# A change to a kernel

A Trainium2 kernel in raw Bass for eight cores. Each change is traced through the code before it is run; then its result is given, and at the end why.

## The inputs

From the reference program:

~~~python
kernel_name = 'mk_rec_standalone_d1_rec_r8_338394'
_drawn_inputs = setup_inputs
def setup_inputs(seed: int=0):
    np.random.seed(seed)
    _w = jnp.asarray
    def _rec_inputs():
        import jax
        import jax.numpy as jnp
        _rk = jax.random.key(seed)
        r_dense_features = -0.000520686 + 1.00062 * jax.random.normal(jax.random.fold_in(_rk, 1), (2048, 512), jnp.float32)
        r_sparse_features = jax.random.randint(jax.random.fold_in(_rk, 2), (26, 2048, 50), 0, 12500, jnp.int32)
        return (r_dense_features, r_sparse_features)
    r_dense_features, r_sparse_features = _rec_inputs()
    def _L0_rec_setup():
        import jax, jax.numpy as jnp
        import numpy as np
        NUM_TABLES = 26
        NUM_EMB = 12500
        EMB_DIM = 64
        DENSE_DIM = 512
        BATCH = 512
        BAG = 50
        HIDDEN_OUT = 512
        def _mlp(x, w1, b1, w2, b2):
            h = jax.nn.relu(x @ w1.T + b1)
            return jax.nn.relu(h @ w2.T + b2)
        key = jax.random.key(seed)
        ks = jax.random.split(key, 12)
        dense_features = jax.random.normal(ks[0], (BATCH, DENSE_DIM), dtype=jnp.float32)
        sparse_features = jax.random.randint(ks[1], (NUM_TABLES, BATCH, BAG), 0, NUM_EMB, dtype=jnp.int64)
        emb_tables = jax.random.normal(ks[2], (NUM_TABLES, NUM_EMB, EMB_DIM), dtype=jnp.float32) * 0.01
        d_w1 = jax.random.normal(ks[3], (DENSE_DIM, DENSE_DIM), dtype=jnp.float32) * (1.0 / np.sqrt(DENSE_DIM))
        d_b1 = jnp.zeros((DENSE_DIM,), dtype=jnp.float32)
        d_w2 = jax.random.normal(ks[4], (EMB_DIM, DENSE_DIM), dtype=jnp.float32) * (1.0 / np.sqrt(DENSE_DIM))
        d_b2 = jnp.zeros((EMB_DIM,), dtype=jnp.float32)
        feat_dim = EMB_DIM * NUM_TABLES + EMB_DIM
        o_w1 = jax.random.normal(ks[5], (HIDDEN_OUT, feat_dim), dtype=jnp.float32) * (1.0 / np.sqrt(feat_dim))
        o_b1 = jnp.zeros((HIDDEN_OUT,), dtype=jnp.float32)
        o_w2 = jax.random.normal(ks[6], (1, HIDDEN_OUT), dtype=jnp.float32) * (1.0 / np.sqrt(HIDDEN_OUT))
        o_b2 = jnp.zeros((1,), dtype=jnp.float32)
        return dict(dense_features=dense_features, sparse_features=sparse_features, emb_tables=emb_tables, d_w1=d_w1, d_b1=d_b1, d_w2=d_w2, d_b2=d_b2, o_w1=o_w1, o_b1=o_b1, o_w2=o_w2, o_b2=o_b2)
    _L0_rec_all = _L0_rec_setup()
    _L0_rec_in = {k: v for k, v in _L0_rec_all.items() if k in ('emb_tables', 'd_w1', 'd_b1', 'd_w2', 'd_b2', 'o_w1', 'o_b1', 'o_w2', 'o_b2')}
    del _L0_rec_all
    return {'r_dense_features': r_dense_features, 'r_sparse_features': r_sparse_features, 'L0_rec_emb_tables': _L0_rec_in['emb_tables'], 'L0_rec_d_w1': _L0_rec_in['d_w1'], 'L0_rec_d_b1': _L0_rec_in['d_b1'], 'L0_rec_d_w2': _L0_rec_in['d_w2'], 'L0_rec_d_b2': _L0_rec_in['d_b2'], 'L0_rec_o_w1': _L0_rec_in['o_w1'], 'L0_rec_o_b1': _L0_rec_in['o_b1'], 'L0_rec_o_w2': _L0_rec_in['o_w2'], 'L0_rec_o_b2': _L0_rec_in['o_b2']}
def setup_inputs(seed=0):
    import zlib
    import numpy as np
    out = dict(_drawn_inputs(seed))
    spreads = {'L0_rec_d_b1': (0.0, 0.1), 'L0_rec_d_b2': (0.0, 0.1), 'L0_rec_o_b1': (0.0, 0.1)}
    factors = {}
    for name, (base, spread) in spreads.items():
        noise = np.random.default_rng([zlib.crc32(name.encode()), seed]).standard_normal(out[name].shape)
        drawn = base * np.exp(spread * noise) if base else spread * noise
        out[name] = jnp.asarray(drawn.astype(out[name].dtype))
    for name, factor in factors.items():
        out[name] = (out[name] * factor).astype(out[name].dtype)
    return out
~~~

## The kernel

This version passes the check below.

~~~python
from contextlib import ExitStack
import numpy as np
import concourse.bass as bass
import concourse.mybir as mybir
P = 128
ALU = mybir.AluOpType
ACT = mybir.ActivationFunctionType
AXX = mybir.AxisListType.X
F32 = mybir.dt.float32
F32R = mybir.dt.float32r
BF16 = mybir.dt.bfloat16
U8 = mybir.dt.uint8
U16 = mybir.dt.uint16
I32 = mybir.dt.int32
CORES = 8
NT, NV, D = 26, 12500, 64
ROWS, BAG = 2048, 50
DI, HID = 512, 512
NB = ROWS // CORES
UNITS = NB // P
GATHERED = 3
NS = NT - GATHERED
LOW = -(-NV // P)
NVP = P * LOW
BL = 14
BLOCKS = LOW // BL
PLANES = 2
ROW_BLOCK = 7
ROW_BLOCKS = LOW // ROW_BLOCK
PAIRS = NB // 2
HALF = 64
IDX_ROWS = HALF + BAG
K1 = IDX_ROWS + 1
ONES = float(np.uint32(0x3F803F80).view(np.float32))
SHIFTS = float(np.uint32(0x4B004B00).view(np.float32))
PAD = 1 << 14
SECOND = 256.0
CP = 8
CC = 2 * CP
CHUNKS = PAIRS // CP
IDX_TABLES = 2
STRIDE = 128
SLOTS = 2
HALF_CHUNKS = 2
HPAIRS = HALF_CHUNKS * CP
ROUNDS = CHUNKS // HALF_CHUNKS
HIGHS = 4
LOWS = 3
PIECES = ((0, 2), (2, 4), (4, 7))
DENSE_PIECE = 2
RING = 3
LATE = 1
ACT_LEAD = 4
DVE_LEAD = 1
HIGH_LEAD = 1
DENSE_STEPS = (3, 4, 5, 6, 8)
GATHERS = GATHERED * UNITS
GROUP = 5
GROUPS = BAG // GROUP
GROUP_RING = 6
ADDS = GROUPS - 1
ADD_ROUNDS = 2
UNIT_STEPS = CHUNKS // 2
TURN_STEP = 2
W_RING = 2
assert LOW == BLOCKS * BL == ROW_BLOCKS * ROW_BLOCK and NB % P == 0 and 2 * D == P and BL == 2 * ROW_BLOCK \
    and LOW <= STRIDE and ROW_BLOCKS == CHUNKS - 2 and BAG % GROUP == 0 \
    and HIGHS == LOWS + HIGH_LEAD
GATHERS = GATHERED * UNITS
IDX_LOADS = -(-NS // IDX_TABLES)
COUNTED_STEPS = NS * CHUNKS
STEPS = COUNTED_STEPS + LATE + ROW_BLOCKS + 1
def place(k):
    return (k + ROW_BLOCKS) % CHUNKS
def block_due(n):
    t, b = divmod(n, BLOCKS)
    return CHUNKS * (t + 1) + LATE + BL // ROW_BLOCK * b
def unit_step(g):
    return UNIT_STEPS * (2 * (NS - 1) * (g + 1) // GATHERS)
def schedule():
    features = {}
    for t in range(NS - 1):
        features["counted", t] = CHUNKS * (t + 2)
    features["counted", NS - 1] = STEPS - 1
    for g in range(GATHERS):
        features["gathered", g] = unit_step(g) + TURN_STEP + 4
    return features, sorted(features, key=features.get)
def build():
    nc = bass.Bass("TRN2", target_bir_lowering=False)
    def dram(name, shape, dt=F32, kind="ExternalInput"):
        return nc.dram_tensor(name, shape, dt, kind=kind).ap()
    tables = dram("tables", [NT, NVP, D])
    pair_idx = dram("pair_idx", [IDX_LOADS, IDX_ROWS, IDX_TABLES, PAIRS], I32)
    bag_idx_in = dram("bag_idx", [P, GATHERS * BAG], I32)
    dense_t = dram("dense_t", [DI, NB])
    dw1_t = dram("dw1_t", [DI, DI])
    dw2_t = dram("dw2_t", [DI, D])
    db1 = dram("db1", [P, DI // P])
    db2 = dram("db2", [D, 1])
    ow1_first = dram("ow1_first", [D + 1, HID])
    ow1_counted = dram("ow1_counted", [NS, P, HID])
    ow1_gathered = dram("ow1_gathered", [GATHERED * D, HID])
    ow2_in = dram("ow2", [P, HID])
    ob2_in = dram("ob2", [P, 1])
    out = dram("out", [NB, 1], kind="ExternalOutput")
    with ExitStack() as ctx:
        def sb(name, shape, dt):
            return ctx.enter_context(nc.sbuf_tensor(name, shape, dt))
        def sem(name):
            return ctx.enter_context(nc.semaphore(name))
        raw = sb("raw", [P, BLOCKS, BL, D], F32)
        planes = sb("planes", [P, RING, BL, PLANES, D], F32)
        counts = sb("counts", [P, CHUNKS, ROW_BLOCK, CHUNKS, CC], F32)
        hot_high = sb("hot_high", [P, HIGHS, HPAIRS // 2, P, 2], BF16)
        hot_low = sb("hot_low", [P, LOWS, HPAIRS // 2, LOW, 2], BF16)
        idx = sb("idx", [P, IDX_TABLES, PAIRS], I32)
        high = sb("high", [P, 2, PAIRS], U16)
        low = sb("low", [P, 2, PAIRS], U16)
        iota = sb("iota", [P, P, 2], U16)
        ident = sb("ident", [P, P], F32)
        feat_t = sb("feat_t", [P, W_RING, NB], F32)
        w1 = sb("w1", [P, W_RING, HID], F32)
        w_ends = sb("w_ends", [P, HID], F32)
        bag_idx = sb("bag_idx_sb", [P, GATHERS * BAG], I32)
        rows_in = sb("rows_in", [P, GROUP_RING, GROUP * D], F32)
        bag_part = sb("bag_part", [P, GROUP * D], F32)
        base = rows_in[:, :, :].rearrange("p r d -> p (r d)")[:, 0:GATHERS * BAG].bitcast(I32)
        dense_out = sb("dense_out", [D + 1, NB], F32)
        b1 = sb("b1", [P, DI // P], F32)
        b2 = sb("b2", [D, 1], F32)
        ob2 = sb("ob2_sb", [P, 1], F32)
        y = sb("y", [P, UNITS], F32)
        slots = ctx.enter_context(nc.psum_tensor("slots", [P, SLOTS, CP * STRIDE], F32))
        hidden = [ctx.enter_context(nc.psum_tensor(f"hidden{k}", [P, 512], F32)) for k in range(UNITS)]
        acc = ctx.enter_context(nc.psum_tensor("acc", [P, 512], F32))
        turned = ctx.enter_context(nc.psum_tensor("turned", [P, 512], F32))
        consts_set = sem("consts_set")
        iota_ready = sem("iota_ready")
        ident_ready = sem("ident_ready")
        tails_set = sem("tails_set")
        idx_loaded = sem("idx_loaded")
        digits_set = sem("digits_set")
        piece_loaded = [sem(f"piece_loaded{i}") for i in range(len(PIECES))]
        block_rounded = sem("block_rounded")
        block_split = sem("block_split")
        hots_set = sem("hots_set")
        weighted_second = sem("weighted_second")
        slot_filled = sem("slot_filled")
        slot_emptied = sem("slot_emptied")
        rows_summed = sem("rows_summed")
        sums_copied = sem("sums_copied")
        gathered_summed = sem("gathered_summed")
        gathered_copied = sem("gathered_copied")
        bag_idx_loaded = sem("bag_idx_loaded")
        base_set = sem("base_set")
        rows_ready = sem("rows_ready")
        group_landed = [sem(f"group_landed{i}") for i in range(GROUP_RING)]
        group_added = sem("group_added")
        dense_loaded = sem("dense_loaded")
        dense_product = sem("dense_product")
        dense_done = sem("dense_done")
        ones_set = sem("ones_set")
        w_loaded = [sem(f"w_loaded{i}") for i in range(W_RING)]
        first_w_loaded = sem("first_w_loaded")
        last_w_loaded = sem("last_w_loaded")
        first_hidden_added = sem("first_hidden_added")
        hidden_added = sem("hidden_added")
        hidden_ready = sem("hidden_ready")
        final_step = sem("final_step")
        y_stored = sem("y_stored")
        dense_words = raw[:, PIECES[DENSE_PIECE][0]:PIECES[DENSE_PIECE][1], :, :].rearrange("p r l d -> p (r l d)")
        dw1 = dense_words[:, 0:4 * DI].rearrange("p (b o) -> p b o", b=4)
        dw2 = dense_words[:, 4 * DI:4 * DI + 4 * D].rearrange("p (b o) -> p b o", b=4)
        x_t = w1[:, :, :].rearrange("p a o -> p (a o)").rearrange("p (b n) -> p b n", b=4)
        dense_hid = [feat_t[:, 0, :], feat_t[:, 1, :], w_ends[:, 0:NB], w_ends[:, NB:2 * NB]]
        weighted = hot_high[:, :, :, :, :].rearrange("p a b c e -> p (a b c e)").bitcast(F32)[:, 0:UNITS * HID] \
            .rearrange("p (k o) -> p k o", k=UNITS)
        block = ctx.enter_context(nc.Block())
        BLOCKS_ALL = NS * BLOCKS
        features, order = schedule()
        place_of = {f: n for n, f in enumerate(order)}
        def stored(t, k):
            if t % 2 == 0:
                return counts[:, 0:ROW_BLOCKS, :, place(k), :]
            return counts[:, place(k), :, 0:ROW_BLOCKS, :].rearrange("p r a n -> p a r n")
        def counted_row(t, a, r):
            return counts[:, a, r, :, :] if t % 2 == 0 else counts[:, :, r, a, :]
        def feature_rows(f):
            return PLANES * D if f[0] == "counted" else D
        def hidden_step(f, k):
            if f[0] == "gathered":
                return features[f] if f[1] % UNITS == k else None
            return min(features[f] + k, STEPS - 1)
        gathered_bank = turned[0:D, 0:P]
        @block.sync
        def _(sp):
            def load_idx(i):
                if i >= 1:
                    sp.wait_ge(digits_set, 2 * IDX_TABLES * i)
                sp.dma_start(idx[0:IDX_ROWS, :, :], pair_idx[i]).then_inc(idx_loaded, 16)
            def load_piece(t, j):
                first, end = PIECES[j]
                if t >= 1:
                    sp.wait_ge(block_split, BLOCKS * (t - 1) + end)
                elif j == DENSE_PIECE:
                    sp.wait_ge(dense_product, 5)
                sp.dma_start(raw[:, first:end, :, :],
                             tables[t].rearrange("(p l) d -> p l d", l=LOW)[:, first * BL:end * BL, :]) \
                  .then_inc(piece_loaded[j], 16)
            def load_weights(n):
                if n >= W_RING:
                    sp.wait_ge(hidden_added, n - W_RING + 1)
                kind, i = order[n]
                rows = feature_rows(order[n])
                src = ow1_counted[i] if kind == "counted" else ow1_gathered[D * (i // UNITS):D * (i // UNITS + 1), :]
                sp.dma_start(w1[0:rows, n % W_RING, :], src).then_inc(w_loaded[n % W_RING], 16)
            def freed(t, j):
                return block_due(BLOCKS * (t - 1) + PIECES[j][1] - 1) - DVE_LEAD
            load_idx(0)
            sp.wait_ge(dense_loaded, 16 * 5)
            weights = 0
            for t in range(NS):
                for j in range(len(PIECES)):
                    while weights < len(order) and t >= 1 and \
                            (weights < W_RING or features[order[weights - W_RING]] + 2 < freed(t, j)):
                        load_weights(weights)
                        weights += 1
                    load_piece(t, j)
                    if (t, j) == (0, DENSE_PIECE):
                        sp.dma_start(w_ends[0:D + 1, :], ow1_first).then_inc(first_w_loaded, 16)
                        sp.dma_start(ob2[:, :], ob2_in).then_inc(last_w_loaded, 16)
                if t % IDX_TABLES == 0 and t // IDX_TABLES + 1 < IDX_LOADS:
                    load_idx(t // IDX_TABLES + 1)
                if t == 1:
                    sp.wait_ge(first_hidden_added, 1)
                    sp.dma_start(w_ends[:, :], ow2_in).then_inc(last_w_loaded, 16)
            for n in range(weights, len(order)):
                load_weights(n)
            sp.wait_ge(final_step, 2 * UNITS + 1)
            sp.dma_start(out.rearrange("(k p) a -> p (k a)", p=P), y[:, :], allow_slow_non_contiguous=True) \
              .then_inc(y_stored, 16)
            sp.wait_ge(y_stored, 16)
        @block.gpsimd
        def _(pool):
            pool.iota(iota[:, :, :], pattern=[[1, P], [0, 2]], base=0, channel_multiplier=0).then_inc(iota_ready, 1)
            pool.dma_start(bag_idx[:, :], bag_idx_in).then_inc(bag_idx_loaded, 16)
            pool.wait_ge(iota_ready, 1)
            tails = hot_high[96:P, :, :, :, :].rearrange("p a b c e -> p a (b c e)").bitcast(F32)
            for i in range(HIGHS):
                pool.memset(tails[:, i, :], ONES).then_inc(tails_set, 1)
                pool.wait_ge(tails_set, i + 1)
            pool.memset(dense_out[D:D + 1, :], 1.0).then_inc(ones_set, 1)
            pool.wait_ge(ones_set, 1)
            pool.memset(ident[:, :], 0.0).then_inc(consts_set, 1)
            pool.wait_ge(consts_set, 1)
            pool.affine_select(out=ident[:, :], in_=ident[:, :], compare_op=ALU.not_equal, fill=1.0,
                               base=0, pattern=[[-1, P]], channel_multiplier=1).then_inc(ident_ready, 1)
            pool.wait_ge(ident_ready, 1)
            pool.iota(base.rearrange("p (t n) -> p t n", t=GATHERED), pattern=[[NVP, GATHERED], [0, UNITS * BAG]],
                      base=NS * NVP, channel_multiplier=0).then_inc(base_set, 1)
            pool.wait_ge(base_set, 1)
            pool.wait_ge(bag_idx_loaded, 16)
            pool.tensor_tensor(bag_idx[:, :], bag_idx[:, :], base, ALU.add).then_inc(rows_ready, 1)
            pool.wait_ge(rows_ready, 1)
            all_rows = tables.rearrange("t v d -> (t v) d")
            for m in range(GATHERS * GROUPS):
                if m >= GROUP_RING:
                    g, k = divmod(m - GROUP_RING, GROUPS)
                    pool.wait_ge(group_added, ADDS * g + max(k, 1))
                for n in range(m * GROUP, (m + 1) * GROUP):
                    j = n % GROUP
                    pool.indirect_dma_start(rows_in[:, m % GROUP_RING, j * D:(j + 1) * D], None, all_rows,
                                            bass.IndirectOffsetOnAxis(ap=bag_idx[:, n:n + 1], axis=0)) \
                        .then_inc(group_landed[m % GROUP_RING], 16)
            for i in range(GROUP_RING):
                pool.wait_ge(group_landed[i], 16 * GROUP * len(range(i, GATHERS * GROUPS, GROUP_RING)))
        @block.tensor
        def _(pe):
            def count_chunk(step):
                r = step // HALF_CHUNKS
                if step % HALF_CHUNKS == 0:
                    pe.wait_ge(weighted_second, r + 1)
                if step >= SLOTS:
                    pe.wait_ge(slot_emptied, step - SLOTS + 1)
                for i in range(CP):
                    pair = CP * (step % HALF_CHUNKS) + i
                    last = pe.matmul(slots[:, step % SLOTS, i * STRIDE:i * STRIDE + LOW],
                                     hot_high[0:K1, r % HIGHS, pair // 2, :, pair % 2],
                                     hot_low[0:K1, r % LOWS, pair // 2, :, pair % 2], start=True, stop=True)
                last.then_inc(slot_filled, 1)
            def sum_rows(t, a):
                if a == 0 and t == NS - 1:
                    pe.wait_ge(slot_emptied, CHUNKS * (t + 1))
                if a == 0 and t >= 1:
                    pe.wait_ge(sums_copied, t)
                n = BLOCKS * t + a * ROW_BLOCK // BL
                if a * ROW_BLOCK % BL == 0:
                    pe.wait_ge(block_split, n + 1)
                for r in range(ROW_BLOCK):
                    row = a * ROW_BLOCK + r
                    mm = pe.matmul(acc[:, 0:NB], planes[:, n % RING, row % BL, :, :].rearrange("p s d -> p (s d)").bitcast(F32R),
                                   counted_row(t, a, r).bitcast(F32R), start=(row == 0), stop=(row == LOW - 1))
                mm.then_inc(rows_summed, 1)
            def dense_product_of(o):
                if o == 0:
                    pe.wait_ge(dense_loaded, 16 * 5)
                if o >= 2:
                    pe.wait_ge(dense_done, o - 1 if o < 4 else 4)
                for b in range(4):
                    if o < 4:
                        last = pe.matmul(hidden[o % 2][:, 0:NB], dw1[:, b, o * P:(o + 1) * P], x_t[:, b, :],
                                         start=(b == 0), stop=(b == 3))
                    else:
                        last = pe.matmul(hidden[0][0:D, 0:NB], dw2[:, b, :], dense_hid[b], start=(b == 0), stop=(b == 3))
                last.then_inc(dense_product, 1)
            def turn_gathered(g):
                if g == 0:
                    pe.wait_ge(ident_ready, 1)
                pe.wait_ge(group_added, ADDS * (g + 1))
                if g > 0:
                    pe.wait_ge(gathered_copied, g)
                for j in range(GROUP):
                    mm = pe.matmul(gathered_bank, bag_part[:, j * D:(j + 1) * D], ident[:, :],
                                   start=(j == 0), stop=(j == GROUP - 1))
                mm.then_inc(gathered_summed, 1)
            def add_hidden(f, k):
                n = place_of[f]
                rows = feature_rows(f)
                cols = slice(k * P, (k + 1) * P) if f[0] == "counted" else slice(0, P)
                if k == 0 or f[0] == "gathered":
                    pe.wait_ge(w_loaded[n % W_RING], 16 * (n // W_RING + 1))
                    if f[0] == "counted":
                        pe.wait_ge(sums_copied, f[1] + 1)
                    else:
                        pe.wait_ge(gathered_copied, f[1] + 1)
                mm = pe.matmul(hidden[k][:, :], feat_t[0:rows, n % W_RING, cols], w1[0:rows, n % W_RING, :],
                               start=False, stop=(n == len(order) - 1))
                if n == len(order) - 1:
                    mm.then_inc(hidden_ready, 1)
                elif k == UNITS - 1 or f[0] == "gathered":
                    mm.then_inc(hidden_added, 1)
            def first_hidden():
                pe.wait_ge(first_w_loaded, 16)
                pe.wait_ge(ones_set, 1)
                pe.wait_ge(dense_done, 5)
                for k in range(UNITS):
                    mm = pe.matmul(hidden[k][:, :], dense_out[:, k * P:(k + 1) * P], w_ends[0:D + 1, :], start=True, stop=False)
                mm.then_inc(first_hidden_added, 1)
            for step in range(STEPS):
                if step < COUNTED_STEPS:
                    count_chunk(step)
                if step in DENSE_STEPS:
                    dense_product_of(DENSE_STEPS.index(step))
                if step == DENSE_STEPS[4] + ROUNDS:
                    first_hidden()
                t, a = divmod(step - LATE, CHUNKS)
                if t >= 1 and a < ROW_BLOCKS:
                    sum_rows(t - 1, a)
                for g in range(GATHERS):
                    if step == unit_step(g) + TURN_STEP:
                        turn_gathered(g)
                for f in order:
                    for k in range(UNITS):
                        if hidden_step(f, k) == step:
                            add_hidden(f, k)
        @block.scalar
        def _(act):
            act.dma_start(x_t[:, :, :], dense_t.rearrange("(b p) n -> p b n", p=P)).then_inc(dense_loaded, 16)
            act.dma_start(dw1[:, :, :], dw1_t.rearrange("(b p) o -> p b o", p=P)).then_inc(dense_loaded, 16)
            act.dma_start(dw2[:, :, :], dw2_t.rearrange("(b p) o -> p b o", p=P)).then_inc(dense_loaded, 16)
            act.dma_start(b1[:, :], db1).then_inc(dense_loaded, 16)
            act.dma_start(b2[:, :], db2).then_inc(dense_loaded, 16)
            act.wait_ge(iota_ready, 1)
            act.activation(y[:, 0:1], iota[:, 0:1, 0], ACT.Copy)
            def dense_layer(o):
                act.wait_ge(dense_product, o + 1)
                if o < 4:
                    dst, src, bias = dense_hid[o], hidden[o % 2][:, 0:NB], b1[:, o:o + 1]
                else:
                    dst, src, bias = dense_out[0:D, :], hidden[0][0:D, 0:NB], b2[:, 0:1]
                act.activation(dst, src, ACT.Relu, bias=bias).then_inc(dense_done, 1)
            def round_block(n):
                t, b = divmod(n, BLOCKS)
                for j, (first, end) in enumerate(PIECES):
                    if b == first:
                        act.wait_ge(piece_loaded[j], 16 * (t + 1))
                if n >= RING:
                    act.wait_ge(rows_summed, BL // ROW_BLOCK * (n - RING + 1))
                act.activation(planes[:, n % RING, :, 0, :].bitcast(F32R), raw[:, n % BLOCKS, :, :], ACT.Copy) \
                    .then_inc(block_rounded, 1)
            def features_free(f):
                if place_of[f] >= W_RING:
                    act.wait_ge(hidden_added, place_of[f] - W_RING + 1)
            def copy_sums(t):
                act.wait_ge(rows_summed, ROW_BLOCKS * (t + 1))
                features_free(("counted", t))
                act.activation(feat_t[:, place_of["counted", t] % W_RING, :], acc[:, 0:NB], ACT.Copy) \
                    .then_inc(sums_copied, 1)
            def copy_gathered(g):
                act.wait_ge(gathered_summed, g + 1)
                features_free(("gathered", g))
                act.activation(feat_t[0:D, place_of["gathered", g] % W_RING, 0:P], gathered_bank, ACT.Copy) \
                    .then_inc(gathered_copied, 1)
            def take_counts(step):
                t, k = divmod(step, CHUNKS)
                assert place(k) >= ROW_BLOCKS or LATE + place(k) < k
                act.wait_ge(slot_filled, step + 1)
                src = slots[:, step % SLOTS, :].bitcast(U8).rearrange("p (i l s) -> p l i s", i=CP, s=4)[:, 0:LOW, :, 0:2] \
                    .rearrange("p (a r) i s -> p a r i s", r=ROW_BLOCK)
                act.activation(stored(t, k).bitcast(F32R).rearrange("p a r (i s) -> p a r i s", s=2), src, ACT.Copy) \
                    .then_inc(slot_emptied, 1)
            blocks = 0
            for i in range(COUNTED_STEPS):
                while blocks < BLOCKS_ALL and block_due(blocks) <= i + ACT_LEAD:
                    round_block(blocks)
                    blocks += 1
                take_counts(i)
                if i - 1 in DENSE_STEPS:
                    dense_layer(DENSE_STEPS.index(i - 1))
                if i % CHUNKS == LATE + ROW_BLOCKS and i >= CHUNKS:
                    copy_sums(i // CHUNKS - 1)
                for g in range(GATHERS):
                    if i == unit_step(g) + TURN_STEP + 2:
                        copy_gathered(g)
            for n in range(blocks, BLOCKS_ALL):
                round_block(n)
            copy_sums(NS - 1)
        @block.vector
        def _(dve):
            rows = slice(0, IDX_ROWS)
            def split_high(t):
                dve.wait_ge(idx_loaded, 16 * (t // IDX_TABLES + 1))
                dve.tensor_scalar(high[rows, t % 2, :], idx[rows, t % IDX_TABLES, :], 1.0 / LOW, -(LOW - 1) / (2 * LOW),
                                  ALU.mult, ALU.add).then_inc(digits_set, 1)
            def split_low(t):
                dve.wait_ge(digits_set, 2 * t + 1)
                dve.scalar_tensor_tensor(low[rows, t % 2, :], high[rows, t % 2, :], -float(LOW), idx[rows, t % IDX_TABLES, :],
                                         ALU.mult, ALU.add).then_inc(digits_set, 1)
            def compare(dst, size, digit, r):
                t, h = divmod(r, ROUNDS)
                shape = [IDX_ROWS, HPAIRS // 2, size, 2]
                a = iota[rows, 0:size, :].unsqueeze(1).to_broadcast(shape)
                b = digit[rows, t % 2, h * HPAIRS:(h + 1) * HPAIRS].rearrange("p (b e) -> p b e", e=2) \
                    .unsqueeze(2).to_broadcast(shape)
                return dve.tensor_tensor(dst, a, b, ALU.is_equal)
            def high_one_hots(r):
                if r % ROUNDS == 0:
                    dve.wait_ge(digits_set, 2 * (r // ROUNDS) + 1)
                compare(hot_high[rows, r % HIGHS, :, :, :], P, high, r).then_inc(hots_set, 1)
            def low_one_hots(r):
                if r % ROUNDS == 0:
                    dve.wait_ge(digits_set, 2 * (r // ROUNDS) + 2)
                compare(hot_low[rows, r % LOWS, :, :, :], LOW, low, r).then_inc(hots_set, 1)
            def weight_second(r, highs):
                second = hot_low[HALF:IDX_ROWS, r % LOWS, :, :, :].rearrange("p b l e -> p (b l e)")
                dve.wait_ge(hots_set, highs + r + 1)
                dve.tensor_scalar(second, second, SECOND, None, ALU.mult).then_inc(weighted_second, 1)
            def take_rest(n):
                dve.wait_ge(block_rounded, n + 1)
                dve.tensor_tensor(planes[:, n % RING, :, 1, :].bitcast(F32R), raw[:, n % BLOCKS, :, :], planes[:, n % RING, :, 0, :], ALU.subtract) \
                    .then_inc(block_split, 1)
            def add_group(g, k):
                m = GROUPS * g + k
                if k == 1:
                    dve.wait_ge(group_landed[(m - 1) % GROUP_RING], 16 * GROUP * ((m - 1) // GROUP_RING + 1))
                    if g > 0:
                        dve.wait_ge(gathered_summed, g)
                else:
                    dve.wait_ge(group_added, ADDS * g + k - 1)
                dve.wait_ge(group_landed[m % GROUP_RING], 16 * GROUP * (m // GROUP_RING + 1))
                before = rows_in[:, (m - 1) % GROUP_RING, :] if k == 1 else bag_part[:, :]
                dve.tensor_tensor(bag_part[:, :], before, rows_in[:, m % GROUP_RING, :], ALU.add).then_inc(group_added, 1)
            dve.memset(hot_low[96:P, :, :, :, :].rearrange("p a b l e -> p (a b l e)").bitcast(F32), SHIFTS)
            split_high(0)
            split_low(0)
            dve.wait_ge(iota_ready, 1)
            highs, blocks = 0, 0
            for r in range(NS * ROUNDS):
                t, i = divmod(r, ROUNDS)
                if i == 3 and t + 1 < NS:
                    split_high(t + 1)
                if r >= LOWS:
                    dve.wait_ge(slot_filled, HALF_CHUNKS * (r - LOWS + 1))
                while highs < NS * ROUNDS and highs <= r + min(r, HIGH_LEAD):
                    if highs < HIGHS:
                        dve.wait_ge(tails_set, highs + 1)
                    high_one_hots(highs)
                    highs += 1
                low_one_hots(r)
                if i == 3 and t + 1 < NS:
                    split_low(t + 1)
                while blocks < BLOCKS_ALL and block_due(blocks) <= HALF_CHUNKS * r + DVE_LEAD:
                    take_rest(blocks)
                    blocks += 1
                weight_second(r, highs)
                for g in range(GATHERS):
                    last = unit_step(g) // HALF_CHUNKS
                    for k in range(1, GROUPS):
                        if r == last - ADD_ROUNDS * (GROUPS - 1 - k):
                            add_group(g, k)
            for n in range(blocks, BLOCKS_ALL):
                take_rest(n)
            dve.wait_ge(last_w_loaded, 16 * 2)
            for k in range(UNITS):
                n = 2 * k
                dve.wait_ge(hidden_ready, k + 1)
                dve.scalar_tensor_tensor(weighted[:, k, :], hidden[k][:, :], 0.0, w_ends[:, :], ALU.max, ALU.mult) \
                    .then_inc(final_step, 1)
                dve.wait_ge(final_step, n + 1)
                dve.tensor_reduce(y[:, k:k + 1], weighted[:, k, :], AXX, ALU.add).then_inc(final_step, 1)
            dve.wait_ge(final_step, 2 * UNITS)
            dve.tensor_scalar(y[:, :], y[:, :], ob2[:, 0:1], 0.0, ALU.add, ALU.max).then_inc(final_step, 1)
    return nc
def kernel(r_dense_features, r_sparse_features, L0_rec_emb_tables, L0_rec_d_w1, L0_rec_d_b1, L0_rec_d_w2, L0_rec_d_b2,
           L0_rec_o_w1, L0_rec_o_b1, L0_rec_o_w2, L0_rec_o_b2):
    from concourse.bass_utils import run_bass_kernel_spmd
    def lay(a):
        return np.ascontiguousarray(np.asarray(a))
    dense, sparse = np.asarray(r_dense_features), np.asarray(r_sparse_features)
    tables = np.zeros((NT, NVP, D), np.float32)
    tables[:, :NV] = np.asarray(L0_rec_emb_tables)
    ow1_t = np.asarray(L0_rec_o_w1).T
    shared = {
        "tables": tables,
        "dw1_t": lay(np.asarray(L0_rec_d_w1).T),
        "dw2_t": lay(np.asarray(L0_rec_d_w2).T),
        "db1": lay(np.asarray(L0_rec_d_b1).reshape(DI // P, P).T),
        "db2": lay(np.asarray(L0_rec_d_b2).reshape(D, 1)),
        "ow1_first": lay(np.concatenate([ow1_t[:D], np.asarray(L0_rec_o_b1).reshape(1, HID)])),
        "ow1_counted": lay(np.concatenate([ow1_t[D:D + NS * D].reshape(NS, D, HID)] * PLANES, axis=1)),
        "ow1_gathered": lay(ow1_t[D + NS * D:]),
        "ow2": lay(np.repeat(np.asarray(L0_rec_o_w2).reshape(1, HID), P, axis=0)),
        "ob2": lay(np.repeat(np.asarray(L0_rec_o_b2).reshape(1, 1), P, axis=0)),
    }
    maps = []
    for c in range(CORES):
        mine = sparse[:, c * NB:(c + 1) * NB, :]
        order = np.concatenate([np.arange(CP * place(k), CP * (place(k) + 1)) for k in range(CHUNKS)])
        bags = mine[:NS].reshape(NS, PAIRS, 2, BAG)[:, order].transpose(2, 0, 3, 1)
        pair_idx = np.full((IDX_LOADS * IDX_TABLES, IDX_ROWS, PAIRS), PAD, np.int32)
        pair_idx[0:NS, 0:BAG] = bags[0]
        pair_idx[0:NS, HALF:IDX_ROWS] = bags[1]
        pair_idx = lay(pair_idx.reshape(IDX_LOADS, IDX_TABLES, IDX_ROWS, PAIRS).transpose(0, 2, 1, 3))
        bag_idx = mine[NS:].reshape(GATHERED, UNITS, P, BAG).transpose(2, 0, 1, 3).reshape(P, GATHERS * BAG)
        maps.append({**shared, "pair_idx": pair_idx, "bag_idx": lay(bag_idx),
                     "dense_t": lay(dense[c * NB:(c + 1) * NB].T)})
    res = run_bass_kernel_spmd(build(), maps, core_ids=list(range(CORES)))
    return np.concatenate([res.results[c]["out"] for c in range(CORES)], axis=0)
~~~

## The check

Each version is built for the chip and then run in the instruction-level simulator with its race detector on. The run must end, and the outputs must be finite and agree with the reference within bounds. A version can fail by a data race, a semaphore race, a deadlock, NaN or inf, wrong values, a read of memory that it has not written, or a refusal by the build. The simulator fills memory that was never written with NaN and refuses most reads of bytes that still belong to an earlier tile. The race detector takes semaphore waits and drains, with what follows from them, as order. Queue order serves between TensorE's matmuls and transposes, except in the row-tile case below; on another engine it does not order a compute instruction's write after an earlier compute instruction's read, whatever the distance. It also counts as data races, when nothing orders them, two engines on one PSUM bank and 32-partition quadrant, reads included; two matmuls from different row tiles of one tiling mode into one bank and quadrant; and two Pool instructions in which different Q7 cores both read or both write the same 16 partitions, the cores being counted from each operand's start partition. A wait on an engine's compute instruction covers its earlier compute instructions. Most reads of SBUF or PSUM bytes last written under another tensor's name are refused, padding included.

## Change 1, to the kernel above

~~~diff
--- before.py
+++ after.py
@@ -47,17 +47,18 @@
 HIGHS = 4
 LOWS = 3
 PIECES = ((0, 2), (2, 4), (4, 7))
-DENSE_PIECE = 2
 RING = 3
 LATE = 1
 ACT_LEAD = 4
 DVE_LEAD = 1
 HIGH_LEAD = 1
-DENSE_STEPS = (3, 4, 5, 6, 8)
+DENSE_FIRST = 4
+DENSE_LAST = DENSE_FIRST + 17
+FIRST_HIDDEN = DENSE_LAST + 6
 GATHERS = GATHERED * UNITS
 GROUP = 5
 GROUPS = BAG // GROUP
-GROUP_RING = 6
+GROUP_RING = 7
 ADDS = GROUPS - 1
 ADD_ROUNDS = 2
 UNIT_STEPS = CHUNKS // 2
@@ -76,7 +77,7 @@
     t, b = divmod(n, BLOCKS)
     return CHUNKS * (t + 1) + LATE + BL // ROW_BLOCK * b
 def unit_step(g):
-    return UNIT_STEPS * (2 * (NS - 1) * (g + 1) // GATHERS)
+    return CHUNKS + UNIT_STEPS * (2 * (NS - 2) * (g + 1) // GATHERS)
 def schedule():
     features = {}
     for t in range(NS - 1):
@@ -124,7 +125,7 @@
         bag_idx = sb("bag_idx_sb", [P, GATHERS * BAG], I32)
         rows_in = sb("rows_in", [P, GROUP_RING, GROUP * D], F32)
         bag_part = sb("bag_part", [P, GROUP * D], F32)
-        base = rows_in[:, :, :].rearrange("p r d -> p (r d)")[:, 0:GATHERS * BAG].bitcast(I32)
+        base = bag_part[:, 0:GATHERS * BAG].bitcast(I32)
         dense_out = sb("dense_out", [D + 1, NB], F32)
         b1 = sb("b1", [P, DI // P], F32)
         b2 = sb("b2", [D, 1], F32)
@@ -168,11 +169,10 @@
         hidden_ready = sem("hidden_ready")
         final_step = sem("final_step")
         y_stored = sem("y_stored")
-        dense_words = raw[:, PIECES[DENSE_PIECE][0]:PIECES[DENSE_PIECE][1], :, :].rearrange("p r l d -> p (r l d)")
-        dw1 = dense_words[:, 0:4 * DI].rearrange("p (b o) -> p b o", b=4)
-        dw2 = dense_words[:, 4 * DI:4 * DI + 4 * D].rearrange("p (b o) -> p b o", b=4)
         x_t = w1[:, :, :].rearrange("p a o -> p (a o)").rearrange("p (b n) -> p b n", b=4)
-        dense_hid = [feat_t[:, 0, :], feat_t[:, 1, :], w_ends[:, 0:NB], w_ends[:, NB:2 * NB]]
+        dw1 = rows_in[:, :, :].rearrange("p r d -> p (r d)")[:, 0:4 * DI].rearrange("p (b o) -> p b o", b=4)
+        dw2 = w_ends[:, 0:4 * D].rearrange("p (b o) -> p b o", b=4)
+        dense_hid = [feat_t[:, 0, :], feat_t[:, 1, :], w_ends[:, 4 * D:4 * D + NB], bag_part[:, 0:NB]]
         weighted = hot_high[:, :, :, :, :].rearrange("p a b c e -> p (a b c e)").bitcast(F32)[:, 0:UNITS * HID] \
             .rearrange("p (k o) -> p k o", k=UNITS)
         block = ctx.enter_context(nc.Block())
@@ -202,14 +202,14 @@
                 first, end = PIECES[j]
                 if t >= 1:
                     sp.wait_ge(block_split, BLOCKS * (t - 1) + end)
-                elif j == DENSE_PIECE:
-                    sp.wait_ge(dense_product, 5)
                 sp.dma_start(raw[:, first:end, :, :],
                              tables[t].rearrange("(p l) d -> p l d", l=LOW)[:, first * BL:end * BL, :]) \
                   .then_inc(piece_loaded[j], 16)
             def load_weights(n):
                 if n >= W_RING:
                     sp.wait_ge(hidden_added, n - W_RING + 1)
+                else:
+                    sp.wait_ge(dense_product, 4)
                 kind, i = order[n]
                 rows = feature_rows(order[n])
                 src = ow1_counted[i] if kind == "counted" else ow1_gathered[D * (i // UNITS):D * (i // UNITS + 1), :]
@@ -226,7 +226,8 @@
                         load_weights(weights)
                         weights += 1
                     load_piece(t, j)
-                    if (t, j) == (0, DENSE_PIECE):
+                    if (t, j) == (1, 0):
+                        sp.wait_ge(dense_product, 5)
                         sp.dma_start(w_ends[0:D + 1, :], ow1_first).then_inc(first_w_loaded, 16)
                         sp.dma_start(ob2[:, :], ob2_in).then_inc(last_w_loaded, 16)
                 if t % IDX_TABLES == 0 and t // IDX_TABLES + 1 < IDX_LOADS:
@@ -263,6 +264,7 @@
             pool.tensor_tensor(bag_idx[:, :], bag_idx[:, :], base, ALU.add).then_inc(rows_ready, 1)
             pool.wait_ge(rows_ready, 1)
             all_rows = tables.rearrange("t v d -> (t v) d")
+            pool.wait_ge(dense_product, 4)
             for m in range(GATHERS * GROUPS):
                 if m >= GROUP_RING:
                     g, k = divmod(m - GROUP_RING, GROUPS)
@@ -301,18 +303,18 @@
                     mm = pe.matmul(acc[:, 0:NB], planes[:, n % RING, row % BL, :, :].rearrange("p s d -> p (s d)").bitcast(F32R),
                                    counted_row(t, a, r).bitcast(F32R), start=(row == 0), stop=(row == LOW - 1))
                 mm.then_inc(rows_summed, 1)
-            def dense_product_of(o):
-                if o == 0:
+            def dense_product_of(o, b):
+                if o == 0 and b == 0:
                     pe.wait_ge(dense_loaded, 16 * 5)
-                if o >= 2:
+                if o >= 2 and b == 0:
                     pe.wait_ge(dense_done, o - 1 if o < 4 else 4)
-                for b in range(4):
-                    if o < 4:
-                        last = pe.matmul(hidden[o % 2][:, 0:NB], dw1[:, b, o * P:(o + 1) * P], x_t[:, b, :],
-                                         start=(b == 0), stop=(b == 3))
-                    else:
-                        last = pe.matmul(hidden[0][0:D, 0:NB], dw2[:, b, :], dense_hid[b], start=(b == 0), stop=(b == 3))
-                last.then_inc(dense_product, 1)
+                if o < 4:
+                    mm = pe.matmul(hidden[o % 2][:, 0:NB], dw1[:, b, o * P:(o + 1) * P], x_t[:, b, :],
+                                   start=(b == 0), stop=(b == 3))
+                else:
+                    mm = pe.matmul(hidden[0][0:D, 0:NB], dw2[:, b, :], dense_hid[b], start=(b == 0), stop=(b == 3))
+                if b == 3:
+                    mm.then_inc(dense_product, 1)
             def turn_gathered(g):
                 if g == 0:
                     pe.wait_ge(ident_ready, 1)
@@ -349,9 +351,11 @@
             for step in range(STEPS):
                 if step < COUNTED_STEPS:
                     count_chunk(step)
-                if step in DENSE_STEPS:
-                    dense_product_of(DENSE_STEPS.index(step))
-                if step == DENSE_STEPS[4] + ROUNDS:
+                if DENSE_FIRST <= step < DENSE_FIRST + 16:
+                    dense_product_of(*divmod(step - DENSE_FIRST, 4))
+                if DENSE_LAST <= step < DENSE_LAST + 4:
+                    dense_product_of(4, step - DENSE_LAST)
+                if step == FIRST_HIDDEN:
                     first_hidden()
                 t, a = divmod(step - LATE, CHUNKS)
                 if t >= 1 and a < ROW_BLOCKS:
@@ -374,6 +378,8 @@
             act.activation(y[:, 0:1], iota[:, 0:1, 0], ACT.Copy)
             def dense_layer(o):
                 act.wait_ge(dense_product, o + 1)
+                if o == 3:
+                    act.wait_ge(rows_ready, 1)
                 if o < 4:
                     dst, src, bias = dense_hid[o], hidden[o % 2][:, 0:NB], b1[:, o:o + 1]
                 else:
@@ -415,8 +421,9 @@
                     round_block(blocks)
                     blocks += 1
                 take_counts(i)
-                if i - 1 in DENSE_STEPS:
-                    dense_layer(DENSE_STEPS.index(i - 1))
+                for o in range(5):
+                    if i == (DENSE_FIRST + 4 * o if o < 4 else DENSE_LAST) + 4:
+                        dense_layer(o)
                 if i % CHUNKS == LATE + ROW_BLOCKS and i >= CHUNKS:
                     copy_sums(i // CHUNKS - 1)
                 for g in range(GATHERS):
~~~

### Trace

1. Hunks in order.
 - Constants: `DENSE_PIECE` and `DENSE_STEPS` go. `DENSE_FIRST=4`, `DENSE_LAST=21`, `FIRST_HIDDEN=27` come, and `GROUP_RING` goes 6→7.
 - `unit_step`: `CHUNKS` is added and `NS-1` becomes `NS-2`, which moves the gathered schedule.
 - `base` moves from `rows_in` to `bag_part`.
 - `dw1` moves from `raw` to `rows_in`, `dw2` to `w_ends[:, 0:256]`, and `dense_hid[2]` and `[3]` to `w_ends[:, 256:512]` and `bag_part[:, 0:256]`.
 - SP: the `dense_product` wait leaves piece 2. `load_weights(0/1)` waits for 4, and the `ow1_first`/`ob2` loads move to (1,0) after a wait for 5.
 - Pool: a wait for `dense_product` 4 comes before the gathers.
 - PE: the dense products become one matmul per step, and `first_hidden` is at step 27.
 - ACT: layer 3 also waits for `rows_ready`; layers run at i=8, 12, 16, 20, 25.

2. Shapes and leftover names. NB=256, PAIRS=128, CHUNKS=16, ROUNDS=8, LOW=98. `base` needs 6*50=300 words of 320. `dw1` needs 2048 words of 7*320=2240. `dw2` takes 4*64=256 words, and `dense_hid[2]` ends at 512, exactly the width of `w_ends`. Every use of `DENSE_PIECE`, `DENSE_STEPS` and `dense_words` is replaced in the diff.

3. Does one more ring slot fit? Bytes per partition: raw 25088, planes 21504, counts 114688, hot_high 16384, hot_low 9408, idx 1024, high, low, iota and ident 4*512=2048, feat_t 2048, w1 4096, w_ends 2048, bag_idx 1200, rows_in 8960, bag_part 1280, dense_out 1024, small ones 32. The total is 210832. The Trainium skill's SBUF page gives 224 KiB less 16 KiB of descriptor scratch, 212992. The spare bytes, about 2,000, cover rounding of a few small tensors.

4. `rows_in` as `dw1`. ACT's DMA writes it. PE reads it after `pe.wait_ge(dense_loaded, 16 * 5)`, through product 3, b=3 at step 19, which brings `dense_product` to 4. Gathers overwrite from word 0. Could one start early? `pool.wait_ge(dense_product, 4)` stands before the loop, so none does. Pool no longer writes `base` there.

5. `bag_part` has three uses. Pool's iota and add finish at `rows_ready`. ACT writes `dense_hid[3]` at i=20 behind `act.wait_ge(rows_ready, 1)`. PE reads it at step 24 after waiting `dense_done` 4. DVE's first write is `add_group(0,1)`. The `group_landed` waits alone only imply `dense_product` 4, so can DVE overwrite before step 24's read? With `unit_step(0)=16+8*7=72`, last=36 and r=36-2*8=20. At r=20 DVE has waited `slot_filled` >= 2*(20-3+1)=36, the increment at PE step 35. Matmuls complete in order and a wait covers the earlier ones, so the read is ordered first.

6. `w_ends`. `dw2` and `dense_hid[2]` are read in product 4, steps 21 to 24. SP writes `ow1_first` after `sp.wait_ge(dense_product, 5)`. `first_hidden` at step 27 waits `first_w_loaded`, and `ow2` waits `first_hidden_added`. The DMA and ACT writes are disjoint columns. Each older write is ordered through PE's waits.

7. `w1` as `x_t`: last read at step 19; `load_weights(0)` and `(1)` are held by the wait for 4. `feat_t` as `dense_hid[0..1]`: last read by step 24; `copy_sums(0)` at i=31 waits `rows_summed` 14, reached at PE step 30. Slot 1 is rewritten at i=47, later still.

8. PSUM. Products 0 to 3 alternate `hidden[0]` and `hidden[1]`. Product 2 at step 12 waits `dense_done` 1, product 3 at step 16 waits 2, product 4 at step 21 waits 4. A group now stays open across count chunks and `sum_rows`. Would their `start=True` clear its bits? The zero region is the output's own bank on the Trainium skill's PSUM page; slots take four banks, the hiddens two, acc and turned one each. The partial sums survive. `first_hidden` waits `dense_done` 5, so ACT has finished with both hidden banks.

9. Cycles around the dense chain. Layer 3 at i=20 needs product 4's count from step 19 and `slot_filled` 21 from step 20; PE step 21 needs that layer. Layer 4 at i=25 needs PE steps 24 and 25; PE blocks for it only at 27. Pool reaches `rows_ready` with no wait on PE or ACT. `slot_emptied` at step 21 needs only take_counts(19). No cycle.

10. SP order. After t=0 it waits `digits_set` 4, set at DVE r=3. At (1,0) it waits `dense_product` 4, then `block_split` 2 (DVE r=9), then product 5 (step 24). Nothing PE needs up to step 24 lies behind that: `load_idx(1)` is already issued, and table 1's first block is rounded at i=29, its piece (1,0) being issued before the wait for 5. `first_w_loaded` needs step 24 only and is consumed at 27. No loop closes.

11. Gather schedule. Units are at 72, 128, 184, 240, 296, 352, and gathered features at 78, 134, 190, 246, 302, 358. Counted features are at 32, 48, ..., 368, then 383. Sorted order starts c0, c1, c2, g0, c3; no gathered step falls inside a counted pair (t, t+1). The closest is g2 at 190 against c10 at 192.
 - `feat_t`: copy_gathered(2) at i=188 has place 12 and needs `hidden_added` 11, reached at 161. copy_sums(10) at i=191 has place 13 and needs 12, reached at 177.
 - `w1`: n=5 needs feature 3 (78+2=80 < freed(5,0)=82), so SP's wait ends before that piece is due. n=13 is loaded when 178 < 182, needed at 192. At the end n=28 waits feature 26 at 358, before (22,2) with freed 364; needed at 383.

12. Ring of seven. m=7 waits max(0,1)=1, the add that reads groups 0 and 1. m=8 waits 1, m=9 waits 2. The last m=59 maps to 52, g=5, k=2, wait 47, which is the add reading group 52. Landing thresholds `m // 7 + 1` match 5 DMAs of 16 each, and a slot's next DMAs are issued only after DVE consumed the previous set, so no increments mix. For g=1, k=1 is at r=64-16=48; it waits `gathered_summed` 1 from step 74, ahead of what DVE needs. The last adds are at r=176 of 184, and PE turns at step 354, after round 176's weighting; `copy_gathered(5)` at i=356 is inside 368.

13. Weighing: buffers, waits, ring indices and steps all close. The riskiest access is DVE's first write of `bag_part` over `dense_hid[3]`, since its `group_landed` waits do not cover product 4. It is closed by `dve.wait_ge(slot_filled, HALF_CHUNKS * (r - LOWS + 1))` at r=20. No fault is found, so the forecast is that this version passes.

Verdict before the run: it passes the check (chance of passing: 90 in 100).

### Result

The version passed the check. It also gave the right result on a Trainium2 chip.

## Why change 1 passed

A near version failed with a data race:

~~~text
RaceCondition: Single-core race (core 0)
WRITE(bag_part) without proper synchronization with prior op READ(bag_part) which is Pool instruction #15, but this WRITE is only synchronized with Pool instructions through #10.
Prior Instruction I-295 :  PL TensorTensor out=[dt.int32@bag_idx_sb_set:[[300, 128], [1, 300]]] in=[dt.int32@bag_idx_sb_set:[[300, 128], [1, 300]], dt.int32@bag_part_set:[[320, 128], [1, 300]]] op=AluOpType.add  update:S[rows_ready]++1
[cut]
~~~

From that version to this one:

~~~diff
--- before.py
+++ after.py
@@ -379,4 +379,6 @@
             def dense_layer(o):
                 act.wait_ge(dense_product, o + 1)
+                if o == 3:
+                    act.wait_ge(rows_ready, 1)
                 if o < 4:
                     dst, src, bias = dense_hid[o], hidden[o % 2][:, 0:NB], b1[:, o:o + 1]
~~~

The change puts two early uses on `bag_part`. Pool's `base` now lies there, written by an iota and read by `pool.tensor_tensor(bag_idx[:, :], bag_idx[:, :], base, ALU.add)`. `dense_hid[3]` is `bag_part[:, 0:NB]`, and ACT writes it in layer 3. Words 0 to 255 of the 300 in `base` are shared. In the kernel before the change `base` was in `rows_in` and `dense_hid[3]` in `w_ends`, so the two never met.

`act.wait_ge(dense_product, o + 1)` orders ACT after PE's products, and those do not wait for Pool's add. `pool.wait_ge(dense_product, 4)` stands after the add and holds Pool, not ACT. Only `if o == 3: act.wait_ge(rows_ready, 1)` makes ACT's write wait for the increment that Pool's add carries, and so for its read and the earlier iota.

The near version lacks just that wait. Its message names Pool instruction #15, the `TensorTensor` reading 300 words of `bag_part` and updating `rows_ready`, and a write synchronized only through #10. The text naming the writer is cut; layer 3 is the likely one, since only its wait differs. The deciding rule, that accesses by two engines to the same bytes, at least one of them a write, need a wait between them, comes from the check and the message, and the Trainium skill's overview agrees.

The trace in hindsight. The forecast was right. Step 5 decided it: it places ACT's write of `dense_hid[3]` "behind `act.wait_ge(rows_ready, 1)`", the line whose absence the near run reports. Step 13 ranks DVE's later write of `bag_part` as riskiest; that order holds too, at `slot_filled` 36 for r=20, but the near run exposes the ACT write.

One count is false. Step 11 says "The closest is g2 at 190 against c10 at 192"; the gap of 2 also occurs at 78 against 80 and at 302 against 304. Its places and waits recount correctly.

The run settles that the build accepts the space of step 3, 210832 bytes, and that no cycle closes in steps 9 and 10. No step rested on left-out lines.

To carry over. When scratch values of two engines move into one buffer, check that the second writer waits for the first user's last read, here through `rows_ready`; a wait on a third engine's products does not cover it unless that engine itself waited.
